# A change to a kernel

A Trainium2 kernel in raw Bass. Each change is traced through the code before it is run; then its result is given, and at the end why.

## The inputs

From the reference program:

~~~python
kernel_name = 'mk_sandwich_d1_jaxref_r8_d82a95'
~~~

The reference program's inputs, by name, type and shape:

~~~text
L0_attn_hidden_states: float32 [2, 1024, 128]
L0_attn_w_q: float32 [128, 128]
L0_attn_w_k: float32 [128, 128]
L0_attn_w_v: float32 [128, 128]
L0_attn_w_b: float32 [128, 4]
L0_attn_conv_q_w: float32 [128, 4]
L0_attn_conv_k_w: float32 [128, 4]
L0_attn_conv_v_w: float32 [128, 4]
L0_attn_fir1: float32 [128, 1]
L0_attn_fir3: float32 [128, 3]
L0_attn_fir7: float32 [128, 7]
L0_attn_fir15: float32 [128, 15]
L0_attn_fir31: float32 [128, 31]
L0_attn_gate_w1: float32 [156, 256]
L0_attn_gate_b1: float32 [256]
L0_attn_gate_w2: float32 [256, 28]
L0_attn_gate_b2: float32 [28]
L0_attn_norm_w: float32 [32]
L0_attn_w_o: float32 [128, 128]
L0_ffn_Wg: float32 [16, 128]
L0_ffn_W1: float32 [16, 128, 128]
L0_ffn_W2: float32 [16, 64, 128]
L0_ffn_Ws1: float32 [128, 256]
L0_ffn_Ws2: float32 [128, 128]
~~~

## The kernel

This version passes the check below. Parts that the changes do not touch are left out, as marked.

~~~python
import concourse.bass as bass
from concourse import mybir
from contextlib import ExitStack
import numpy as np
NB, SEQ, D = 2, 1024, 128
H, DH, C = 4, 32, 32
TILES = 4
TB = SEQ // TILES
TT = NB * TB
NCH = TB // C
G = NB * NCH
A = 4
Q = TB // A
FIRS = (31, 15, 7, 3)
MS = [(k + 3 + 3) // 4 for k in FIRS]
MX = MS[0]
NS = 7
STREAM = (4, 3, 2, 1, 0, 5, 6)
E, HE, HS = 16, 64, 128
PAIRS = E // 2
LN_EPS, L2_EPS, RMS_EPS, GATE_EPS = 1e-5, 1e-6, 1e-5, 0.02
LEVELS = 5
C_ID = 0
C_ONES = 128
C_I32 = 256
C_LOW = 288
C_UP = 320
C_LEV = 352
C_HEAD = 512
C_SEL = 512 + 1024
C_END = C_SEL + PAIRS * 128
# ... lines 32 to 48 left out
def build(nc, x_dram, w_q, w_k, w_v, w_b, conv_q, conv_k, conv_v, fir1, fir3, fir7, fir15, fir31,
          gate_w1, gate_b1, gate_w2, gate_b2, norm_w, w_o, Wg, W1, W2, Ws1, Ws2, consts, out):
    f32, bf16 = mybir.dt.float32, mybir.dt.bfloat16
    ALU, ACT, AX = mybir.AluOpType, mybir.ActivationFunctionType, mybir.AxisListType
    ctx = ExitStack()
    with ctx:
        def sb(name, shape, dt=f32):
            return ctx.enter_context(nc.sbuf_tensor(name, shape, dt))
        def sem(name):
            return ctx.enter_context(nc.semaphore(name))
        cst = sb("cst", [128, C_HEAD])
# ... lines 60 to 72 left out
        wtap = sb("wtap", [128, 3, 4, 128])
# ... lines 74 to 96 left out
        x_all = sb("x_all", [128, TILES, A, 128])
        st = sb("st", [128, A, 6])
        mv = sb("mv", [128, A, 2])
        rs = sb("rs", [128, 3, 2 * A * H])
        rnT = sb("rnT", [2 * A * H, 128])
        spare = sb("spare", [1, 1])
        xn = sb("xn", [128, A, 128])
        xnT = sb("xnT", [128, NB, 3 + TB])
        kqs = sb("kqs", [128, 2, TT])
        vF = sb("vF", [128, TT])
        vP = sb("vP", [128, TT])
        sq = sb("sq", [128, 2, TT])
        kq = sb("kq", [128, G, 2, C])
        beta = sb("beta", [128, TT])
# ... lines 111 to 114 left out
        LT = sb("LT", [128, G, C])
        X = sb("X", [128, G, C])
        XT = sb("XT", [128, G, C])
        M1 = sb("M1", [128, G, C])
# ... lines 119 to 121 left out
        S = sb("S", [128, 2, NB, DH])
# ... lines 123 to 126 left out
        SM = sb("SM", [128, NS, A, H, DH])
# ... lines 128 to 140 left out
        y1 = sb("y1", [128, A, 128])
        x1 = sb("x1", [128, A, 128])
        x2n = y1
# ... lines 144 to 153 left out
        cwT = sb("cwT", [48, TT], bf16)
        zT = oT
        PS = ctx.enter_context(nc.psum_tensor("PS", [128, 8 * 512], f32))
        def bank(i, n=1):
            return PS[:, 512 * i:512 * (i + n)]
        w_in = sem("w_in")
        w_late = sem("w_late")
# ... lines 161 to 165 left out
        toep_ready = sem("toep_ready")
        dve = sem("dve")
        poolc = sem("poolc")
        names = """xn_ready xnT_ps xnT_ready halo qkv_ps beta_ps kq_silu sq_done silu_done vP_done beta_exp
             v4_halo v4_ready ssq_ps rn_ready rnT_ps rnT_ready rnF_ps kq_ready gram_ps x_ready m1_ps m1_ready
             m2_ps T_ready ks_ps r_ready u_ps u_ready ds_ps s_ready o_ps oF_ready fir_ps fir_out vt_ps vt_out
             dt_ps dt_out mix_in stat_ready statT_ps statT_ready hid_ps hid_ready logit_ps z_ready zabs z_exp
# ... lines 173 to 197 left out
        W_IN, W_LATE = 16 * len(early), 16 * len(late)
# ... lines 199 to 245 left out
        def _(eng):
# ... lines 247 to 251 left out
            def tokens_to_features(k):
                if not isinstance(k, int):
                    eng.wait_ge(s["beta_ps"], k)
                    eng.wait_ge(s["hid_ps"], 2 * k)
                eng.activation(xnT[:, :, 0:3], xnT[:, :, TB:TB + 3], ACT.Copy).then_inc(s["halo"], 1)
                eng.wait_ge(s["xnT_ps"], k + 1)
                eng.wait_ge(s["halo"], k + 1)
                eng.activation(xnT[:, :, 3:3 + TB].rearrange("p b (q a) -> p a q b", a=A),
                               bank(0).rearrange("p (a q b) -> p a q b", a=A, b=NB), ACT.Copy).then_inc(s["xnT_ready"], 1)
            def silus(k):
                eng.wait_ge(s["qkv_ps"], k + 1)
                eng.activation(kqs[:, 0, :], bank(1), ACT.Silu)
                eng.activation(kqs[:, 1, :], bank(2), ACT.Silu).then_inc(s["kq_silu"], 1)
                eng.wait_ge(s["kq_silu"], k + 1)
                eng.activation(sq[:, :, :], kqs[:, :, :], ACT.Square).then_inc(s["sq_done"], 1)
                eng.activation(vF[:, :], bank(3), ACT.Silu).then_inc(s["silu_done"], 1)
                eng.activation(vP[:, :].rearrange("p (a q b) -> p b q a", a=A, b=NB),
                               bank(3).rearrange("p (b q a) -> p b q a", a=A, b=NB), ACT.Silu).then_inc(s["vP_done"], 1)
                eng.wait_ge(s["beta_ps"], k + 1)
                eng.activation(beta[:, :], bank(0), ACT.Tanh, scale=0.5).then_inc(s["beta_exp"], 1)
                eng.activation(v4[:, :, 0:8, :], v4[:, :, Q:Q + 8, :], ACT.Copy).then_inc(s["v4_halo"], 1)
                eng.wait_ge(s["silu_done"], k + 1)
                eng.wait_ge(s["v4_halo"], k + 1)
                for h in range(H):
                    for b in range(4):
                        t = eng.activation(v4[32 * b:32 * b + 32, h, 8:8 + Q, :],
                                           vF[32 * h:32 * h + 32, :].rearrange("p (n q a) -> p q n a", n=NB, a=4)[:, :, :, b],
                                           ACT.Copy)
                t.then_inc(s["v4_ready"], 1)
            def scan_u(k, n):
                eng.wait_ge(s["u_ps"], NCH * k + n + 1)
                eng.activation(u[:, :, :], bank(0)[:, 64:128].rearrange("p (b i) -> p b i", b=NB), ACT.Copy).then_inc(s["u_ready"], 1)
            def fir_out(k, h):
                if h == 0 and not isinstance(k, int):
                    eng.wait_ge(s["mixed"], k)
                eng.wait_ge(s["fir_ps"], 4 * k + h + 1)
                eng.activation(SM[:, 0:4, :, h, :],
                               bank((7, 3)[h % 2]).rearrange("p (s a c) -> p s a c", s=4, a=A),
                               ACT.Copy).then_inc(s["fir_out"], 1)
            def v_stream(k):
                eng.wait_ge(s["vt_ps"], k + 1)
                eng.activation(SM[:, 6, :, :, :].rearrange("p a h c -> p (a h c)"), bank(2), ACT.Copy).then_inc(s["vt_out"], 1)
            def delta_stream(k):
                eng.wait_ge(s["dt_ps"], k + 1)
                eng.activation(SM[:, 5, :, :, :].rearrange("p a h c -> p (a h c)"), bank(3), ACT.Copy).then_inc(s["dt_out"], 1)
            def gate_statistics(k):
                eng.wait_ge(s["statT_ps"], k + 1)
                eng.activation(statT.rearrange("s (b q a) -> s a q b", b=NB, a=A),
                               bank(0)[0:NS * H, :].rearrange("s (a q b) -> s a q b", a=A, b=NB),
                               ACT.Copy, scale=1.0 / DH).then_inc(s["statT_ready"], 1)
            def gate(k):
                for i in range(2):
                    eng.wait_ge(s["hid_ps"], 2 * k + i + 1)
                    eng.activation(hid[:, i, :].rearrange("p (a q b) -> p b q a", a=A, b=NB),
                                   bank(4 + i).rearrange("p (b q a) -> p b q a", a=A, b=NB), ACT.Gelu, bias=gb1[:, i:i + 1]).then_inc(s["hid_ready"], 1)
                eng.wait_ge(s["z_ready"], k + 1)
                eng.activation(za[:, :, :], z[:, :, :], ACT.Abs).then_inc(s["zabs"], 1)
                eng.wait_ge(s["zabs"], k + 1)
                eng.activation(ze[:, :, :], za[:, :, :], ACT.Exp, scale=-1.0).then_inc(s["z_exp"], 1)
                eng.wait_ge(s["z_exp"], k + 1)
                eng.activation(zl[:, :, :], ze[:, :, :], ACT.Ln, bias=one[:, :]).then_inc(s["z_ln"], 1)
            def o_features(k):
                eng.wait_ge(s["oT_ps"], k + 1)
                eng.activation(oT[:, :], bank(6), ACT.Copy).then_inc(s["oT_ready"], 1)
            def x2_features(k):
                eng.wait_ge(s["x2T_ps"], k + 1)
                eng.activation(x2T[:, :], bank(6), ACT.Copy).then_inc(s["x2T_ready"], 1)
            def router_exp(k):
                eng.wait_ge(s["re_in"], k + 1)
                eng.activation(re[:, :, :], rrep[:, :, :], ACT.Exp).then_inc(s["re_out"], 1)
            def expert(k, j):
                n = (PAIRS + 1) * k + j
                eng.wait_ge(s["gate_ps"], n + 1)
                if j >= 2:
                    eng.wait_ge(s["h_ready"], n - 1)
                eng.activation(sg[:, j % 2, :], bank(5), ACT.Silu).then_inc(s["sg_ready"], 1)
            def z_features(k):
                eng.wait_ge(s["z_ps"], (PAIRS + 1) * (k + 1))
                eng.activation(zT[:, :], bank(7), ACT.Copy).then_inc(s["zT_ready"], 1)
            def tile(one_, two):
                if two is not None:
                    gate_statistics(two)
                    gate(two)
                if one_ is not None:
                    tokens_to_features(one_)
                    silus(one_)
                if two is not None:
                    o_features(two)
                if one_ is not None:
                    for h in range(3):
                        fir_out(one_, h)
                if two is not None:
                    x2_features(two)
                    expert(two, 0)
                if one_ is not None:
                    fir_out(one_, 3)
                if two is not None:
                    router_exp(two)
                if one_ is not None:
                    v_stream(one_)
                for n in range(NCH):
                    if one_ is not None:
                        scan_u(one_, n)
                    if two is not None:
                        expert(two, n + 1)
                if two is not None:
                    z_features(two)
                if one_ is not None:
                    delta_stream(one_)
# ... lines 361 to 366 left out
        def _(eng):
            cnt = [0]
            base = [0]
            def carry_wait():
                V.memset(spare[0:1, 0:1], 0.0)
            def link(ins):
                cnt[0] += 1
                ins.then_inc(dve, 1)
                eng.wait_ge(dve, base[0] + cnt[0])
            V = nc.vector
            def bc(ap, n=G):
                return ap.unsqueeze(1).to_broadcast([128, n, 32])
            def inv_sqrt(n):
                v, y, t = rs[:, 0, 0:n], rs[:, 1, 0:n], rs[:, 2, 0:n]
                i32 = mybir.dt.int32
                link(V.tensor_scalar(y.bitcast(i32), v.bitcast(i32), 1, None, ALU.logical_shift_right))
                link(V.tensor_scalar(y.bitcast(i32), y.bitcast(i32), -1.0, float(0x5F3759DF), ALU.mult, ALU.add))
                for _ in range(3):
                    link(V.tensor_tensor(t, y, y, ALU.mult))
                    link(V.scalar_tensor_tensor(out=t, in0=t, scalar=-0.5, in1=v, op0=ALU.mult, op1=ALU.mult))
                    link(V.scalar_tensor_tensor(out=y, in0=t, scalar=1.5, in1=y, op0=ALU.add, op1=ALU.mult))
            def layer_norm(src, dst, ready=None, eps_=LN_EPS):
                for a in range(A):
                    t = V.bn_stats(st[:, a, :], src(a))
                link(t)
                carry_wait()
                for a in range(A):
                    t = V.bn_aggr(mv[:, a, :], st[:, a, :])
                link(t)
                link(V.tensor_scalar(rs[:, 0, 0:A], mv[:, :, 1], eps_, None, ALU.add))
                inv_sqrt(A)
                for a in range(A):
                    t = V.tensor_scalar(dst[:, a, :], src(a), mv[:, a, 0:1], rs[:, 1, a:a + 1],
                                        ALU.subtract, ALU.mult)
                if ready is not None:
                    t.then_inc(ready, 1)
                return t
            eng.wait_ge(w_in, W_IN)
            eng.wait_ge(init, 8)
            V.tensor_copy(identb[:, :], ident)
            V.tensor_copy(wb_rep[:, :, :], wb_raw[:, :].unsqueeze(2).to_broadcast([128, H, 32]))
# ... lines 408 to 426 left out
            def feature_groups(ap):
                return ap.rearrange("p (g i) -> p g i", g=G)
            def norm_x(k):
                xk = lambda a: x_all[:, bass.ds(k, 1), a, :].rearrange("p k d -> p (k d)")
                layer_norm(xk, xn, s["xn_ready"])
            def values_and_beta(k):
                eng.wait_ge(s["silu_done"], k + 1)
                V.transpose(vB[:, :, :], feature_groups(vF[:, :]))
                eng.wait_ge(s["beta_exp"], k + 1)
                link(V.tensor_scalar(beta[:, :], beta[:, :], 0.5, 0.5, ALU.mult, ALU.add))
                V.transpose(betaB[:, :, :], feature_groups(beta[:, :]))
            def inverse_norms(k):
                eng.wait_ge(s["ssq_ps"], k + 1)
                link(V.tensor_scalar(rs[:, 0, :], bank(1)[:, 0:2 * A * H], L2_EPS, None, ALU.add))
                inv_sqrt(2 * A * H)
                V.tensor_copy(rs[:, 2, :], rs[:, 1, :]).then_inc(s["rn_ready"], 1)
                eng.wait_ge(s["rnT_ps"], k + 1)
                V.tensor_copy(rnT[:, :], bank(1)[0:2 * A * H, 128:256]).then_inc(s["rnT_ready"], 1)
            def normalise(k):
                eng.wait_ge(s["rnF_ps"], k + 1)
                for i in range(2):
                    t = V.tensor_tensor(kq[:, :, i, :], feature_groups(kqs[:, i, :]), feature_groups(bank(1 + i)), ALU.mult)
                link(t)
                V.transpose(kB[:, :, :], kq[:, :, 0, :]).then_inc(s["kq_ready"], 1)
            def gram_out(k):
                eng.wait_ge(s["gram_ps"], k + 1)
                for f in range(2):
                    gram = bank(1 + f).rearrange("p (g w i) -> p g w i", g=G // 2, w=2)
                    gs = slice(8 * f, 8 * f + 8)
                    V.tensor_tensor(attnT[:, gs, :], gram[:, :, 1, :], bc(up, 8), ALU.mult)
                    t = V.tensor_tensor(tmpB[:, gs, :], gram[:, :, 0, :], bc(low, 8), ALU.mult)
                link(t)
                link(V.tensor_tensor(Lc[:, :, :], tmpB[:, :, :], betaB[:, :, :], ALU.mult))
                link(V.transpose(LT[:, :, :], Lc[:, :, :]))
                link(V.tensor_tensor(M1[:, :, :], Lc[:, :, :], bc(cst[:, C_LEV:C_LEV + 32]), ALU.mult))
                V.tensor_tensor(X[:, :, :], bc(eye32), M1[:, :, :], ALU.subtract).then_inc(s["x_ready"], 2)
                eng.wait_ge(s["x_ready"], 10 * k + 2)
                V.transpose(XT[:, :, :], X[:, :, :])
            def level_a(k, l):
                lev = cst[:, C_LEV + 32 * l:C_LEV + 32 * l + 32]
                for f in range(2):
                    eng.wait_ge(s["m1_ps"], 8 * k + 2 * (l - 1) + f + 1)
                    V.tensor_tensor(M1[:, 8 * f:8 * f + 8, :], bank(1 + f)[:, 0:256].rearrange("p (g i) -> p g i", g=8),
                                    bc(lev, 8), ALU.mult).then_inc(s["m1_ready"], 1)
            def level_b(k, l):
                for f in range(2):
                    gs = slice(8 * f, 8 * f + 8)
                    eng.wait_ge(s["m2_ps"], 8 * k + 2 * (l - 1) + f + 1)
                    V.tensor_tensor(X[:, gs, :], X[:, gs, :], bank(1 + f)[:, 256:512].rearrange("p (g i) -> p g i", g=8),
                                    ALU.subtract).then_inc(s["x_ready"], 1)
                    eng.wait_ge(s["x_ready"], 10 * k + 2 * l + f + 1)
                    if l < LEVELS - 1:
                        V.transpose(XT[:, gs, :], X[:, gs, :])
                    else:
                        link(V.transpose(XT[:, gs, :], X[:, gs, :]))
                        V.tensor_tensor(XT[:, gs, :], XT[:, gs, :], betaB[:, gs, :], ALU.mult).then_inc(s["T_ready"], 1)
            def scan_r(k, n):
                eng.wait_ge(s["ks_ps"], NCH * k + n + 1)
                V.tensor_tensor(r[:, :, :], vB[:, :, :].rearrange("p (b n) i -> p b n i", b=NB)[:, :, n, :],
                                bank(0)[:, 0:64].rearrange("p (b i) -> p b i", b=NB), ALU.subtract).then_inc(s["r_ready"], 1)
# ... lines 487 to 490 left out
            def stats(i):
                return V.tensor_reduce(out=stat[:, :, i, :], in_=SM[:, i, :, :, :], op=ALU.add, axis=AX.X,
                                       apply_absolute_value=True)
# ... lines 494 to 510 left out
            def delta_statistics(k):
                eng.wait_ge(s["dt_out"], k + 1)
                stats(5).then_inc(s["stat_ready"], 1)
            def logits_out(k):
                eng.wait_ge(s["logit_ps"], k + 1)
                V.tensor_tensor(z[:, :, :], bank(7)[:, 0:A * NS * H].rearrange("p (a n) -> p a n", a=A),
                                gb2[:, :, :].rearrange("p s h -> p (s h)").unsqueeze(1).to_broadcast([128, A, NS * H]), ALU.add).then_inc(s["z_ready"], 1)
            def mix(k):
                eng.wait_ge(s["z_ln"], k + 1)
                link(V.scalar_tensor_tensor(out=z[:, :, :], in0=z[:, :, :], scalar=0.0, in1=zl[:, :, :], op0=ALU.max, op1=ALU.add))
                zf = z[:, :, :].rearrange("p a (s h) -> p a s h", s=NS)
                link(V.tensor_scalar(z[:, :, :], z[:, :, :], GATE_EPS, None, ALU.add))
                link(V.tensor_reduce(out=wsum[:, :, :], in_=z[:, :, :].rearrange("p a (s h) -> p a h s", s=NS), op=ALU.add, axis=AX.X))
                link(V.reciprocal(wsum[:, :, :], wsum[:, :, :]))
                link(V.tensor_tensor(wt[:, :, :, :], zf, wsum[:, :, :].unsqueeze(2).to_broadcast([128, A, NS, H]), ALU.mult))
                def weigh(i, dst):
                    return V.tensor_tensor(dst, SM[:, i, :, :, :],
                                           wt[:, :, i, :].unsqueeze(3).to_broadcast([128, A, H, DH]), ALU.mult)
                weigh(0, acc[:, 0, :, :, :])
                link(weigh(1, prod[:, 1, :, :, :]))
                for i in range(1, NS):
                    t = V.tensor_tensor(acc[:, i % 2, :, :, :], acc[:, (i - 1) % 2, :, :, :], prod[:, i % 2, :, :, :], ALU.add)
                    if i < NS - 1:
                        t = weigh(i + 1, prod[:, (i + 1) % 2, :, :, :])
                    link(t)
                o = acc[:, (NS - 1) % 2, :, :, :]
                pr = prod[:, 0, :, :, :]
                link(V.tensor_tensor(pr, o, o, ALU.mult))
                link(V.tensor_reduce(out=ss[:, :, :], in_=pr, op=ALU.add, axis=AX.X))
                link(V.tensor_scalar(rs[:, 0, 0:A * H], ss[:, :, :].rearrange("p a h -> p (a h)"), 1.0 / DH, RMS_EPS, ALU.mult, ALU.add))
                inv_sqrt(A * H)
                V.tensor_tensor(pr, o, rs[:, 1, 0:A * H].rearrange("p (a h) -> p a h", a=A).unsqueeze(3).to_broadcast([128, A, H, DH]), ALU.mult).then_inc(s["mixed"], 1)
            def residual(k):
                eng.wait_ge(s["y_ps"], k + 1)
                link(layer_norm(lambda a: bank(4)[:, 128 * a:128 * a + 128], y1))
                link(V.tensor_tensor(x1[:, :, :], y1[:, :, :], x_all[:, bass.ds(k, 1), :, :].rearrange("p k a d -> p (k a) d"), ALU.add))
                layer_norm(lambda a: x1[:, a, :], x2n, s["x2_ready"])
            def router(k):
                eng.wait_ge(s["router_ps"], k + 1)
                link(V.tensor_copy(rl[:, :, :], bank(6)[:, 0:A * E].rearrange("p (a e) -> p a e", a=A)))
                carry_wait()
                for a in range(A):
                    t = V.max(top8[:, a, :], rl[:, a, :])
                link(t)
                V.tensor_tensor(rrep[:, :, :], rl[:, :, :], top8[:, :, 0:1].to_broadcast([128, A, E]), ALU.subtract).then_inc(s["re_in"], 1)
                V.tensor_copy(want2[:, :, 0:2], top8[:, :, 0:2])
                link(V.memset(want2[:, :, 2:8], 3.0e38))
                carry_wait()
                for a in range(A):
                    t = V.match_replace(out=cwr[:, 0, a, :], in_to_replace=want2[:, a, :], in_values=rl[:, a, :], imm_value=-3.0e38)
                link(t)
                link(V.tensor_tensor(cwr[:, 1, :, :], rl[:, :, :], cwr[:, 0, :, :], ALU.is_gt))
                eng.wait_ge(s["re_out"], k + 1)
                link(V.tensor_reduce(out=rsum[:, :], in_=re[:, :, :], op=ALU.add, axis=AX.X))
                link(V.reciprocal(rsum[:, :], rsum[:, :]))
                link(V.tensor_tensor(cw[:, :, :], re[:, :, :], cwr[:, 1, :, :], ALU.mult))
                link(V.tensor_tensor(cw[:, :, :], cw[:, :, :], rsum[:, :].unsqueeze(2).to_broadcast([128, A, E]), ALU.mult))
                link(V.tensor_copy(cw3[:, :, 0, :], cw[:, :, :]))
                link(V.tensor_tensor(cwr[:, 0, :, :], cw[:, :, :], cw3[:, :, 0, :], ALU.subtract))
                link(V.tensor_copy(cw3[:, :, 1, :], cwr[:, 0, :, :]))
                link(V.tensor_tensor(cwr[:, 1, :, :], cwr[:, 0, :, :], cw3[:, :, 1, :], ALU.subtract))
                V.tensor_copy(cw3[:, :, 2, :], cwr[:, 1, :, :]).then_inc(s["cw_ready"], 1)
                eng.wait_ge(s["cwT_ps"], k + 1)
                V.tensor_copy(cwT[:, :], bank(6)[0:48, 0:256].bitcast(bf16)).then_inc(s["cwT_ready"], 1)
            def weigh_expert(k, j):
                eng.wait_ge(s["sg_ready"], (PAIRS + 1) * k + j + 1)
                if j > 0:
                    eng.wait_ge(s["wts_ps"], PAIRS * k + j)
                    V.tensor_tensor(sc[:, j % 2, :], sg[:, j % 2, :], bank(6), ALU.mult).then_inc(s["sc_ready"], 1)
            def expert_hidden(k, j):
                n = (PAIRS + 1) * k + j
                if j > 0:
                    eng.wait_ge(s["sc_ready"], PAIRS * k + j)
                eng.wait_ge(s["up_ps"], n + 1)
                a_ = sc if j > 0 else sg
                if j >= 2:
                    carry_wait()
                    eng.wait_ge(s["z_ps"], n - 1)
                V.tensor_tensor(hT[:, j % 2, :], a_[:, j % 2, :], bank(4), ALU.mult).then_inc(s["h_ready"], 1)
            def result(k):
                eng.wait_ge(s["yo_ps"], k + 1)
                link(layer_norm(lambda a: bank(6)[:, 128 * a:128 * a + 128], y1))
                V.tensor_tensor(x_all[:, bass.ds(k, 1), :, :].rearrange("p k a d -> p (k a) d"), y1[:, :, :], x1[:, :, :], ALU.add).then_inc(s["y_ready"], 1)
            def tile(at, one_, two):
                base[0], cnt[0] = at, 0
                if one_ is not None:
                    norm_x(one_)
                if two is not None:
                    logits_out(two)
                    mix(two)
                if one_ is not None:
                    values_and_beta(one_)
                    inverse_norms(one_)
                if two is not None:
                    residual(two)
                if one_ is not None:
                    normalise(one_)
                if two is not None:
                    weigh_expert(two, 0)
                    expert_hidden(two, 0)
                    router(two)
                if one_ is not None:
                    gram_out(one_)
                    for l in range(1, LEVELS):
                        level_a(one_, l)
                        level_b(one_, l)
                for n in range(NCH):
                    if one_ is not None:
                        scan_r(one_, n)
                    if two is not None:
                        weigh_expert(two, n + 1)
                    if one_ is not None:
                        scan_s(one_, n)
                    if two is not None:
                        expert_hidden(two, n + 1)
                    if one_ is not None:
                        statistics(one_, n)
                if one_ is not None:
                    delta_out(one_)
                    delta_statistics(one_)
                if two is not None:
                    result(two)
                return cnt[0]
# ... lines 634 to 641 left out
        def _(eng):
            T = nc.tensor
            eng.wait_ge(w_in, W_IN)
            eng.wait_ge(init, 8)
            def mm(o, lhsT, rhs, start=True, stop=True):
                return T.matmul(o, lhsT, rhs, start=start, stop=stop)
# ... lines 648 to 654 left out
            def carry_wait():
                T.matmul(bank(0)[:, 448:480], identb[:, :], identb[:, 0:32], start=True, stop=True)
            def mm4(o, lhsT, rhs, start=True, stop=True):
                for h in range(H):
                    q = slice(32 * h, 32 * h + 32)
                    t = T.matmul(o[q, :], lhsT[q, :], rhs[q, :], start=start, stop=stop, tile_position=(32 * h, 32 * h))
                return t
# ... lines 662 to 665 left out
            def flat(ap):
                return ap.rearrange("p h c -> p (h c)")
            def x_transposes(k):
                eng.wait_ge(s["xn_ready"], k + 1)
                transposes(0, lambda a: xn[:, a, :]).then_inc(s["xnT_ps"], 1)
            def projections(k):
                eng.wait_ge(s["xnT_ready"], k + 1)
                if not isinstance(k, int):
                    eng.wait_ge(s["vt_out"], k)
                    eng.wait_ge(s["dt_out"], k)
                for j, i in enumerate((1, 0, 2)):
                    for tap in range(4):
                        t = mm(bank(1 + j), wtap[:, i, tap, :], xnT[:, :, tap:tap + TB], start=tap == 0, stop=tap == 3)
                t.then_inc(s["qkv_ps"], 1)
                mm(bank(0), flat(wb_rep[:, :, :]), xnT[:, :, 3:3 + TB]).then_inc(s["beta_ps"], 1)
            def square_sums(k):
                eng.wait_ge(s["sq_done"], k + 1)
                for i in range(2):
                    for a in range(A):
                        c = H * (A * i + a)
                        t = mm(bank(1)[:, c:c + H], sq[:, i, 128 * a:128 * a + 128], cst[:, C_ONES:C_ONES + 128:DH])
                t.then_inc(s["ssq_ps"], 1)
            def norm_rows(k):
                eng.wait_ge(s["rn_ready"], k + 1)
                T.transpose(bank(1)[0:2 * A * H, 128:256], rs[:, 2, :], ident).then_inc(s["rnT_ps"], 1)
                eng.wait_ge(s["vP_done"], k + 1)
                eng.wait_ge(s["rnT_ready"], k + 1)
                for i in range(2):
                    for a in range(A):
                        t = mm(bank(1 + i)[:, 128 * a:128 * a + 128], headsel[:, A * i + a, :], rnT[:, :])
                t.then_inc(s["rnF_ps"], 1)
            def grams(k):
                eng.wait_ge(s["kq_ready"], k + 1)
                carry_wait()
                for g in range(G):
                    t = mm4(PS[:, 512 + 64 * g:512 + 64 * g + 64], kq[:, g, 0, :], kq[:, g, :, :].rearrange("p w i -> p (w i)"))
                t.then_inc(s["gram_ps"], 1)
            def level_a(k, l):
                for f in range(2):
                    eng.wait_ge(s["x_ready"], 10 * k + 2 * (l - 1) + f + 1)
                    carry_wait()
                    for g in range(8):
                        t = mm4(bank(1 + f)[:, 32 * g:32 * g + 32], LT[:, 8 * f + g, :], X[:, 8 * f + g, :])
                    t.then_inc(s["m1_ps"], 1)
            def level_b(k, l):
                for f in range(2):
                    eng.wait_ge(s["m1_ready"], 8 * k + 2 * (l - 1) + f + 1)
                    carry_wait()
                    for g in range(8):
                        t = mm4(bank(1 + f)[:, 256 + 32 * g:256 + 32 * g + 32], XT[:, 8 * f + g, :], M1[:, 8 * f + g, :])
                    t.then_inc(s["m2_ps"], 1)
            def fir(k, h):
                if h == 0 and not isinstance(k, int):
                    eng.wait_ge(s["z_ready"], k)
                if h == 0:
                    eng.wait_ge(s["v4_ready"], k + 1)
                if h == 0 and isinstance(k, int):
                    eng.wait_ge(toep_ready, 1)
                if h >= 2:
                    eng.wait_ge(s["fir_out"], H * k + h - 1)
                for m in range(MX):
                    w = 128 * sum(m < x for x in MS)
                    t = mm(bank((7, 3)[h % 2])[:, 0:w], v4[:, h, 8 - m:8 - m + Q, :].rearrange("p q b -> p (q b)"),
                           toep[m][:, h, :, :, :].rearrange("p s a c -> p (s a c)"), start=m == 0, stop=m == MX - 1)
                t.then_inc(s["fir_ps"], 1)
# ... lines 731 to 756 left out
            def v_tokens(k):
                transposes(2, lambda a: vP[:, 128 * a:128 * a + 128]).then_inc(s["vt_ps"], 1)
            def delta_tokens(k):
                eng.wait_ge(s["oF_ready"], k + 1)
                transposes(3, lambda a: oF[:, 128 * a:128 * a + 128]).then_inc(s["dt_ps"], 1)
# ... lines 762 to 777 left out
            def output_projection(k):
                eng.wait_ge(s["mixed"], k + 1)
                transposes(6, lambda a: flat(prod[:, 0, a, :, :])).then_inc(s["oT_ps"], 1)
                eng.wait_ge(s["oT_ready"], k + 1)
                for a in range(A):
                    t = mm(bank(4)[:, 128 * a:128 * a + 128], oT[:, 128 * a:128 * a + 128], wo[:, :])
                t.then_inc(s["y_ps"], 1)
            def router(k):
                eng.wait_ge(s["x2_ready"], k + 1)
                transposes(6, lambda a: x2n[:, a, :]).then_inc(s["x2T_ps"], 1)
                eng.wait_ge(s["x2T_ready"], k + 1)
                for a in range(A):
                    t = mm(bank(6)[:, E * a:E * a + E], x2T[:, 128 * a:128 * a + 128], wgT[:, :])
                t.then_inc(s["router_ps"], 1)
            def router_weights(k):
                eng.wait_ge(s["cw_ready"], k + 1)
                for a in range(A):
                    t = T.transpose(bank(6)[:, 0:256].bitcast(bf16)[:, 128 * a:128 * a + 128],
                                    cw3[:, a, :, :].rearrange("p c e -> p (c e)"), identb[:, :])
                t.then_inc(s["cwT_ps"], 1)
                eng.wait_ge(s["cwT_ready"], k + 1)
            def expert_gate(k, j):
                if j > 0:
                    eng.wait_ge(s["sg_ready"], (PAIRS + 1) * k + j)
                mm(bank(5), flat(w1[:, j - 1, 1, :, :]) if j else ws1[:, HS:2 * HS], x2T[:, :]).then_inc(s["gate_ps"], 1)
            def expert_weights(k, j):
                if j > 1:
                    eng.wait_ge(s["sc_ready"], PAIRS * k + j - 1)
                mm(bank(6), selb[:, j - 1, :], cwT[:, :]).then_inc(s["wts_ps"], 1)
            def expert_up(k, j):
                if j > 0:
                    eng.wait_ge(s["h_ready"], (PAIRS + 1) * k + j)
                mm(bank(4), flat(w1[:, j - 1, 0, :, :]) if j else ws1[:, 0:HS], x2T[:, :]).then_inc(s["up_ps"], 1)
            def expert_down(k, j):
                eng.wait_ge(s["h_ready"], (PAIRS + 1) * k + j + 1)
                mm(bank(7), w2[:, j - 1, :] if j else ws2[:, :], hT[:, j % 2, :],
                   start=j == 0, stop=j == PAIRS).then_inc(s["z_ps"], 1)
            def expert_tokens(k):
                eng.wait_ge(s["zT_ready"], k + 1)
                transposes(6, lambda a: zT[:, 128 * a:128 * a + 128]).then_inc(s["yo_ps"], 1)
            def tile(one_, two):
                if two is not None:
                    hidden(two)
                    logits(two)
                if one_ is not None:
                    x_transposes(one_)
                    projections(one_)
                    square_sums(one_)
                    fir(one_, 0)
                    fir(one_, 1)
                if two is not None:
                    output_projection(two)
                if one_ is not None:
                    norm_rows(one_)
                    fir(one_, 2)
                if two is not None:
                    router(two)
                    expert_gate(two, 0)
                    expert_up(two, 0)
                if one_ is not None:
                    fir(one_, 3)
                if two is not None:
                    router_weights(two)
                if one_ is not None:
                    grams(one_)
                    for l in range(1, LEVELS):
                        level_a(one_, l)
                        level_b(one_, l)
                    eng.wait_ge(s["T_ready"], 2 * one_ + 2)
                    eng.wait_ge(s["fir_out"], H * one_ + H)
                    v_tokens(one_)
                def filler(i):
                    if two is not None and i == 0:
                        expert_weights(two, n + 1)
                        expert_gate(two, n + 1)
                    elif two is not None and i == 1:
                        expert_up(two, n + 1)
                    elif two is not None:
                        expert_down(two, n)
                for n in range(NCH):
                    if one_ is not None:
                        scan(one_, n, filler)
                    else:
                        for i in range(3):
                            filler(i)
                if two is not None:
                    expert_down(two, PAIRS)
                if one_ is not None:
                    delta_tokens(one_)
                if two is not None:
                    expert_tokens(two)
# ... lines 869 to 874 left out
LOOP_STEPS = 119
_INS = ["hidden_states", "w_q", "w_k", "w_v", "w_b", "conv_q_w", "conv_k_w", "conv_v_w", "fir1", "fir3", "fir7",
        "fir15", "fir31", "gate_w1", "gate_b1", "gate_w2", "gate_b2", "norm_w", "w_o"]
_FFN = ["Wg", "W1", "W2", "Ws1", "Ws2"]
def kernel(**inputs):
# ... lines 880 to 888 left out
    for name, a in arrays.items():
        args.append(nc.dram_tensor(name, a.shape, _mybir.dt.from_np(a.dtype), kind="ExternalInput").ap())
    out = nc.dram_tensor("out", (NB, SEQ, D), _mybir.dt.float32, kind="ExternalOutput").ap()
# ... lines 892 to 895 left out
~~~

## The check

Each version is built for the chip and then run in the instruction-level simulator with its race detector on. The run must end, and the outputs must be finite and agree with the reference within bounds. A version can fail by a data race, a semaphore race, a deadlock, NaN or inf, wrong values, a read of memory that it has not written, or a refusal by the build. The simulator fills memory that was never written with NaN and refuses most reads of bytes that still belong to an earlier tile. The race detector takes semaphore waits and drains, with what follows from them, as order. Queue order serves between TensorE's matmuls and transposes, except in the row-tile case below; on another engine it does not order a compute instruction's write after an earlier compute instruction's read, whatever the distance. It also counts as data races, when nothing orders them, two engines on one PSUM bank and 32-partition quadrant, reads included; two matmuls from different row tiles of one tiling mode into one bank and quadrant; and two Pool instructions in which different Q7 cores both read or both write the same 16 partitions, the cores being counted from each operand's start partition. A wait on an engine's compute instruction covers its earlier compute instructions. Most reads of SBUF or PSUM bytes last written under another tensor's name are refused, padding included.

## Change 1, to the kernel above

~~~diff
--- before.py
+++ after.py
@@ -154,6 +154,7 @@
         cwT = sb("cwT", [48, TT], bf16)
         zT = oT
         PS = ctx.enter_context(nc.psum_tensor("PS", [128, 8 * 512], f32))
+        LEVEL_STEPS = 4 * (LEVELS - 1)
         def bank(i, n=1):
             return PS[:, 512 * i:512 * (i + n)]
         w_in = sem("w_in")
@@ -166,7 +167,7 @@
         toep_ready = sem("toep_ready")
         dve = sem("dve")
         poolc = sem("poolc")
-        names = """xn_ready xnT_ps xnT_ready halo qkv_ps beta_ps kq_silu sq_done silu_done vP_done beta_exp
+        names = """xn_ready xnT_ps xnT_ready halo v_ps kq_ps beta_ps kq_silu sq_done silu_done vP_done beta_exp
              v4_halo v4_ready ssq_ps rn_ready rnT_ps rnT_ready rnF_ps kq_ready gram_ps x_ready m1_ps m1_ready
              m2_ps T_ready ks_ps r_ready u_ps u_ready ds_ps s_ready o_ps oF_ready fir_ps fir_out vt_ps vt_out
              dt_ps dt_out mix_in stat_ready statT_ps statT_ready hid_ps hid_ready logit_ps z_ready zabs z_exp
@@ -258,17 +259,11 @@
                 eng.wait_ge(s["halo"], k + 1)
                 eng.activation(xnT[:, :, 3:3 + TB].rearrange("p b (q a) -> p a q b", a=A),
                                bank(0).rearrange("p (a q b) -> p a q b", a=A, b=NB), ACT.Copy).then_inc(s["xnT_ready"], 1)
-            def silus(k):
-                eng.wait_ge(s["qkv_ps"], k + 1)
-                eng.activation(kqs[:, 0, :], bank(1), ACT.Silu)
-                eng.activation(kqs[:, 1, :], bank(2), ACT.Silu).then_inc(s["kq_silu"], 1)
-                eng.wait_ge(s["kq_silu"], k + 1)
-                eng.activation(sq[:, :, :], kqs[:, :, :], ACT.Square).then_inc(s["sq_done"], 1)
+            def values(k):
+                eng.wait_ge(s["v_ps"], k + 1)
                 eng.activation(vF[:, :], bank(3), ACT.Silu).then_inc(s["silu_done"], 1)
                 eng.activation(vP[:, :].rearrange("p (a q b) -> p b q a", a=A, b=NB),
                                bank(3).rearrange("p (b q a) -> p b q a", a=A, b=NB), ACT.Silu).then_inc(s["vP_done"], 1)
-                eng.wait_ge(s["beta_ps"], k + 1)
-                eng.activation(beta[:, :], bank(0), ACT.Tanh, scale=0.5).then_inc(s["beta_exp"], 1)
                 eng.activation(v4[:, :, 0:8, :], v4[:, :, Q:Q + 8, :], ACT.Copy).then_inc(s["v4_halo"], 1)
                 eng.wait_ge(s["silu_done"], k + 1)
                 eng.wait_ge(s["v4_halo"], k + 1)
@@ -278,6 +273,17 @@
                                            vF[32 * h:32 * h + 32, :].rearrange("p (n q a) -> p q n a", n=NB, a=4)[:, :, :, b],
                                            ACT.Copy)
                 t.then_inc(s["v4_ready"], 1)
+            def silus(k):
+                for i in range(2):
+                    eng.wait_ge(s["kq_ps"], 2 * k + i + 1)
+                    eng.activation(kqs[:, i, :], bank(1 + i), ACT.Silu).then_inc(s["kq_silu"], 1)
+                eng.wait_ge(s["kq_silu"], 2 * k + 2)
+                eng.activation(sq[:, :, :], kqs[:, :, :], ACT.Square).then_inc(s["sq_done"], 1)
+                eng.wait_ge(s["beta_ps"], k + 1)
+                eng.activation(beta[:, :], bank(0), ACT.Tanh, scale=0.5).then_inc(s["beta_exp"], 1)
+            def norms_back(k):
+                eng.wait_ge(s["rnT_ps"], k + 1)
+                eng.activation(rnT[:, :], bank(1)[0:2 * A * H, 128:256], ACT.Copy).then_inc(s["rnT_ready"], 1)
             def scan_u(k, n):
                 eng.wait_ge(s["u_ps"], NCH * k + n + 1)
                 eng.activation(u[:, :, :], bank(0)[:, 64:128].rearrange("p (b i) -> p b i", b=NB), ACT.Copy).then_inc(s["u_ready"], 1)
@@ -304,6 +310,7 @@
                     eng.wait_ge(s["hid_ps"], 2 * k + i + 1)
                     eng.activation(hid[:, i, :].rearrange("p (a q b) -> p b q a", a=A, b=NB),
                                    bank(4 + i).rearrange("p (b q a) -> p b q a", a=A, b=NB), ACT.Gelu, bias=gb1[:, i:i + 1]).then_inc(s["hid_ready"], 1)
+            def softplus(k):
                 eng.wait_ge(s["z_ready"], k + 1)
                 eng.activation(za[:, :, :], z[:, :, :], ACT.Abs).then_inc(s["zabs"], 1)
                 eng.wait_ge(s["zabs"], k + 1)
@@ -334,18 +341,20 @@
                     gate(two)
                 if one_ is not None:
                     tokens_to_features(one_)
+                if two is not None:
+                    softplus(two)
+                if one_ is not None:
+                    values(one_)
                     silus(one_)
                 if two is not None:
                     o_features(two)
                 if one_ is not None:
-                    for h in range(3):
+                    norms_back(one_)
+                    for h in range(H):
                         fir_out(one_, h)
                 if two is not None:
                     x2_features(two)
                     expert(two, 0)
-                if one_ is not None:
-                    fir_out(one_, 3)
-                if two is not None:
                     router_exp(two)
                 if one_ is not None:
                     v_stream(one_)
@@ -385,7 +394,7 @@
                     link(V.tensor_tensor(t, y, y, ALU.mult))
                     link(V.scalar_tensor_tensor(out=t, in0=t, scalar=-0.5, in1=v, op0=ALU.mult, op1=ALU.mult))
                     link(V.scalar_tensor_tensor(out=y, in0=t, scalar=1.5, in1=y, op0=ALU.add, op1=ALU.mult))
-            def layer_norm(src, dst, ready=None, eps_=LN_EPS):
+            def moments(src):
                 for a in range(A):
                     t = V.bn_stats(st[:, a, :], src(a))
                 link(t)
@@ -393,14 +402,16 @@
                 for a in range(A):
                     t = V.bn_aggr(mv[:, a, :], st[:, a, :])
                 link(t)
-                link(V.tensor_scalar(rs[:, 0, 0:A], mv[:, :, 1], eps_, None, ALU.add))
-                inv_sqrt(A)
+                link(V.tensor_scalar(rs[:, 0, 0:A], mv[:, :, 1], LN_EPS, None, ALU.add))
+            def scaled(src, dst):
                 for a in range(A):
                     t = V.tensor_scalar(dst[:, a, :], src(a), mv[:, a, 0:1], rs[:, 1, a:a + 1],
                                         ALU.subtract, ALU.mult)
-                if ready is not None:
-                    t.then_inc(ready, 1)
                 return t
+            def layer_norm(src, dst):
+                moments(src)
+                inv_sqrt(A)
+                return scaled(src, dst)
             eng.wait_ge(w_in, W_IN)
             eng.wait_ge(init, 8)
             V.tensor_copy(identb[:, :], ident)
@@ -428,7 +439,7 @@
                 return ap.rearrange("p (g i) -> p g i", g=G)
             def norm_x(k):
                 xk = lambda a: x_all[:, bass.ds(k, 1), a, :].rearrange("p k d -> p (k d)")
-                layer_norm(xk, xn, s["xn_ready"])
+                layer_norm(xk, xn).then_inc(s["xn_ready"], 1)
             def values_and_beta(k):
                 eng.wait_ge(s["silu_done"], k + 1)
                 V.transpose(vB[:, :, :], feature_groups(vF[:, :]))
@@ -440,8 +451,6 @@
                 link(V.tensor_scalar(rs[:, 0, :], bank(1)[:, 0:2 * A * H], L2_EPS, None, ALU.add))
                 inv_sqrt(2 * A * H)
                 V.tensor_copy(rs[:, 2, :], rs[:, 1, :]).then_inc(s["rn_ready"], 1)
-                eng.wait_ge(s["rnT_ps"], k + 1)
-                V.tensor_copy(rnT[:, :], bank(1)[0:2 * A * H, 128:256]).then_inc(s["rnT_ready"], 1)
             def normalise(k):
                 eng.wait_ge(s["rnF_ps"], k + 1)
                 for i in range(2):
@@ -462,16 +471,17 @@
                 V.tensor_tensor(X[:, :, :], bc(eye32), M1[:, :, :], ALU.subtract).then_inc(s["x_ready"], 2)
                 eng.wait_ge(s["x_ready"], 10 * k + 2)
                 V.transpose(XT[:, :, :], X[:, :, :])
-            def level_a(k, l):
-                lev = cst[:, C_LEV + 32 * l:C_LEV + 32 * l + 32]
-                for f in range(2):
-                    eng.wait_ge(s["m1_ps"], 8 * k + 2 * (l - 1) + f + 1)
-                    V.tensor_tensor(M1[:, 8 * f:8 * f + 8, :], bank(1 + f)[:, 0:256].rearrange("p (g i) -> p g i", g=8),
+            def level(k, i):
+                l, f = 1 + i // 4, i % 2
+                gs = slice(8 * f, 8 * f + 8)
+                n = 8 * k + 2 * (l - 1) + f + 1
+                if i % 4 < 2:
+                    lev = cst[:, C_LEV + 32 * l:C_LEV + 32 * l + 32]
+                    eng.wait_ge(s["m1_ps"], n)
+                    V.tensor_tensor(M1[:, gs, :], bank(1 + f)[:, 0:256].rearrange("p (g i) -> p g i", g=8),
                                     bc(lev, 8), ALU.mult).then_inc(s["m1_ready"], 1)
-            def level_b(k, l):
-                for f in range(2):
-                    gs = slice(8 * f, 8 * f + 8)
-                    eng.wait_ge(s["m2_ps"], 8 * k + 2 * (l - 1) + f + 1)
+                else:
+                    eng.wait_ge(s["m2_ps"], n)
                     V.tensor_tensor(X[:, gs, :], X[:, gs, :], bank(1 + f)[:, 256:512].rearrange("p (g i) -> p g i", g=8),
                                     ALU.subtract).then_inc(s["x_ready"], 1)
                     eng.wait_ge(s["x_ready"], 10 * k + 2 * l + f + 1)
@@ -540,11 +550,21 @@
                 link(V.tensor_scalar(rs[:, 0, 0:A * H], ss[:, :, :].rearrange("p a h -> p (a h)"), 1.0 / DH, RMS_EPS, ALU.mult, ALU.add))
                 inv_sqrt(A * H)
                 V.tensor_tensor(pr, o, rs[:, 1, 0:A * H].rearrange("p (a h) -> p a h", a=A).unsqueeze(3).to_broadcast([128, A, H, DH]), ALU.mult).then_inc(s["mixed"], 1)
-            def residual(k):
-                eng.wait_ge(s["y_ps"], k + 1)
-                link(layer_norm(lambda a: bank(4)[:, 128 * a:128 * a + 128], y1))
-                link(V.tensor_tensor(x1[:, :, :], y1[:, :, :], x_all[:, bass.ds(k, 1), :, :].rearrange("p k a d -> p (k a) d"), ALU.add))
-                layer_norm(lambda a: x1[:, a, :], x2n, s["x2_ready"])
+            def residual(k, step):
+                y = lambda a: bank(4)[:, 128 * a:128 * a + 128]
+                x = lambda a: x1[:, a, :]
+                if step == 0:
+                    eng.wait_ge(s["y_ps"], k + 1)
+                    moments(y)
+                elif step == 1 or step == 4:
+                    inv_sqrt(A)
+                elif step == 2:
+                    link(scaled(y, y1))
+                    link(V.tensor_tensor(x1[:, :, :], y1[:, :, :], x_all[:, bass.ds(k, 1), :, :].rearrange("p k a d -> p (k a) d"), ALU.add))
+                elif step == 3:
+                    moments(x)
+                else:
+                    scaled(x, x2n).then_inc(s["x2_ready"], 1)
             def router(k):
                 eng.wait_ge(s["router_ps"], k + 1)
                 link(V.tensor_copy(rl[:, :, :], bank(6)[:, 0:A * E].rearrange("p (a e) -> p a e", a=A)))
@@ -560,6 +580,7 @@
                     t = V.match_replace(out=cwr[:, 0, a, :], in_to_replace=want2[:, a, :], in_values=rl[:, a, :], imm_value=-3.0e38)
                 link(t)
                 link(V.tensor_tensor(cwr[:, 1, :, :], rl[:, :, :], cwr[:, 0, :, :], ALU.is_gt))
+            def router_shares(k):
                 eng.wait_ge(s["re_out"], k + 1)
                 link(V.tensor_reduce(out=rsum[:, :], in_=re[:, :, :], op=ALU.add, axis=AX.X))
                 link(V.reciprocal(rsum[:, :], rsum[:, :]))
@@ -570,6 +591,7 @@
                 link(V.tensor_copy(cw3[:, :, 1, :], cwr[:, 0, :, :]))
                 link(V.tensor_tensor(cwr[:, 1, :, :], cwr[:, 0, :, :], cw3[:, :, 1, :], ALU.subtract))
                 V.tensor_copy(cw3[:, :, 2, :], cwr[:, 1, :, :]).then_inc(s["cw_ready"], 1)
+            def router_rows(k):
                 eng.wait_ge(s["cwT_ps"], k + 1)
                 V.tensor_copy(cwT[:, :], bank(6)[0:48, 0:256].bitcast(bf16)).then_inc(s["cwT_ready"], 1)
             def weigh_expert(k, j):
@@ -591,6 +613,18 @@
                 eng.wait_ge(s["yo_ps"], k + 1)
                 link(layer_norm(lambda a: bank(6)[:, 128 * a:128 * a + 128], y1))
                 V.tensor_tensor(x_all[:, bass.ds(k, 1), :, :].rearrange("p k a d -> p (k a) d"), y1[:, :, :], x1[:, :, :], ALU.add).then_inc(s["y_ready"], 1)
+            def between_levels(k, i):
+                if i < 6:
+                    residual(k, i)
+                elif i == 7:
+                    router(k)
+                elif i == 8:
+                    weigh_expert(k, 0)
+                    expert_hidden(k, 0)
+                elif i == 9:
+                    router_shares(k)
+                elif i == 12:
+                    router_rows(k)
             def tile(at, one_, two):
                 base[0], cnt[0] = at, 0
                 if one_ is not None:
@@ -599,21 +633,15 @@
                     logits_out(two)
                     mix(two)
                 if one_ is not None:
+                    inverse_norms(one_)
                     values_and_beta(one_)
-                    inverse_norms(one_)
-                if two is not None:
-                    residual(two)
-                if one_ is not None:
                     normalise(one_)
-                if two is not None:
-                    weigh_expert(two, 0)
-                    expert_hidden(two, 0)
-                    router(two)
-                if one_ is not None:
                     gram_out(one_)
-                    for l in range(1, LEVELS):
-                        level_a(one_, l)
-                        level_b(one_, l)
+                for i in range(LEVEL_STEPS):
+                    if one_ is not None:
+                        level(one_, i)
+                    if two is not None:
+                        between_levels(two, i)
                 for n in range(NCH):
                     if one_ is not None:
                         scan_r(one_, n)
@@ -673,10 +701,10 @@
                 if not isinstance(k, int):
                     eng.wait_ge(s["vt_out"], k)
                     eng.wait_ge(s["dt_out"], k)
-                for j, i in enumerate((1, 0, 2)):
+                for n, i in ((3, 2), (1, 1), (2, 0)):
                     for tap in range(4):
-                        t = mm(bank(1 + j), wtap[:, i, tap, :], xnT[:, :, tap:tap + TB], start=tap == 0, stop=tap == 3)
-                t.then_inc(s["qkv_ps"], 1)
+                        t = mm(bank(n), wtap[:, i, tap, :], xnT[:, :, tap:tap + TB], start=tap == 0, stop=tap == 3)
+                    t.then_inc(s["v_ps" if n == 3 else "kq_ps"], 1)
                 mm(bank(0), flat(wb_rep[:, :, :]), xnT[:, :, 3:3 + TB]).then_inc(s["beta_ps"], 1)
             def square_sums(k):
                 eng.wait_ge(s["sq_done"], k + 1)
@@ -700,20 +728,18 @@
                 for g in range(G):
                     t = mm4(PS[:, 512 + 64 * g:512 + 64 * g + 64], kq[:, g, 0, :], kq[:, g, :, :].rearrange("p w i -> p (w i)"))
                 t.then_inc(s["gram_ps"], 1)
-            def level_a(k, l):
-                for f in range(2):
+            def level(k, i):
+                l, f = 1 + i // 4, i % 2
+                if i % 4 < 2:
                     eng.wait_ge(s["x_ready"], 10 * k + 2 * (l - 1) + f + 1)
-                    carry_wait()
-                    for g in range(8):
-                        t = mm4(bank(1 + f)[:, 32 * g:32 * g + 32], LT[:, 8 * f + g, :], X[:, 8 * f + g, :])
-                    t.then_inc(s["m1_ps"], 1)
-            def level_b(k, l):
-                for f in range(2):
+                    lhsT, rhs, at, done = LT, X, 0, "m1_ps"
+                else:
                     eng.wait_ge(s["m1_ready"], 8 * k + 2 * (l - 1) + f + 1)
-                    carry_wait()
-                    for g in range(8):
-                        t = mm4(bank(1 + f)[:, 256 + 32 * g:256 + 32 * g + 32], XT[:, 8 * f + g, :], M1[:, 8 * f + g, :])
-                    t.then_inc(s["m2_ps"], 1)
+                    lhsT, rhs, at, done = XT, M1, 256, "m2_ps"
+                carry_wait()
+                for g in range(8):
+                    t = mm4(bank(1 + f)[:, at + 32 * g:at + 32 * g + 32], lhsT[:, 8 * f + g, :], rhs[:, 8 * f + g, :])
+                t.then_inc(s[done], 1)
             def fir(k, h):
                 if h == 0 and not isinstance(k, int):
                     eng.wait_ge(s["z_ready"], k)
@@ -795,13 +821,14 @@
                     t = T.transpose(bank(6)[:, 0:256].bitcast(bf16)[:, 128 * a:128 * a + 128],
                                     cw3[:, a, :, :].rearrange("p c e -> p (c e)"), identb[:, :])
                 t.then_inc(s["cwT_ps"], 1)
-                eng.wait_ge(s["cwT_ready"], k + 1)
             def expert_gate(k, j):
                 if j > 0:
                     eng.wait_ge(s["sg_ready"], (PAIRS + 1) * k + j)
                 mm(bank(5), flat(w1[:, j - 1, 1, :, :]) if j else ws1[:, HS:2 * HS], x2T[:, :]).then_inc(s["gate_ps"], 1)
             def expert_weights(k, j):
-                if j > 1:
+                if j == 1:
+                    eng.wait_ge(s["cwT_ready"], k + 1)
+                else:
                     eng.wait_ge(s["sc_ready"], PAIRS * k + j - 1)
                 mm(bank(6), selb[:, j - 1, :], cwT[:, :]).then_inc(s["wts_ps"], 1)
             def expert_up(k, j):
@@ -824,25 +851,24 @@
                     projections(one_)
                     square_sums(one_)
                     fir(one_, 0)
+                if two is not None:
+                    output_projection(two)
+                if one_ is not None:
+                    norm_rows(one_)
                     fir(one_, 1)
-                if two is not None:
-                    output_projection(two)
-                if one_ is not None:
-                    norm_rows(one_)
+                    grams(one_)
                     fir(one_, 2)
-                if two is not None:
-                    router(two)
-                    expert_gate(two, 0)
-                    expert_up(two, 0)
-                if one_ is not None:
                     fir(one_, 3)
-                if two is not None:
-                    router_weights(two)
-                if one_ is not None:
-                    grams(one_)
-                    for l in range(1, LEVELS):
-                        level_a(one_, l)
-                        level_b(one_, l)
+                for i in range(LEVEL_STEPS):
+                    if one_ is not None:
+                        level(one_, i)
+                    if two is not None and i == 6:
+                        router(two)
+                        expert_gate(two, 0)
+                        expert_up(two, 0)
+                    if two is not None and i == 11:
+                        router_weights(two)
+                if one_ is not None:
                     eng.wait_ge(s["T_ready"], 2 * one_ + 2)
                     eng.wait_ge(s["fir_out"], H * one_ + H)
                     v_tokens(one_)
~~~

### Trace

1. Hunks in order.
- Names: `LEVEL_STEPS` = 16; `qkv_ps` is replaced by `v_ps` and `kq_ps`.
- ACT: `silus` splits into `values` (bank 3) and `silus` (banks 1, 2, 0). `kq_silu` now rises by 2 per tile. `norms_back` takes over the `rnT` copy. `softplus` leaves `gate`. All four `fir_out` calls precede `x2_features`.
- DVE: `layer_norm` splits into `moments`, `inv_sqrt` and `scaled`. `residual` becomes six steps and `router` three parts. Both run inside a 16-step level loop. `inverse_norms` precedes `values_and_beta`.
- PE: projections run in bank order 3, 1, 2. `level` is flattened. `output_projection`, `fir` and `grams` move. `router` goes to i=6 and `router_weights` to i=11. The `cwT_ready` wait moves to `expert_weights`.

2. Projections. The old `enumerate((1, 0, 2))` gave weight 1 to bank 1, 0 to bank 2 and 2 to bank 3; the new pairs give the same. `v_ps` rises once and `kq_ps` twice per tile. For k=0, `silus` waits for 1 then 2; for k=3, for 7 then 8. `kq_silu` reaches 2k+2 before Square reads `kqs`. ACT reads bank 3 while PE writes banks 1 and 2, and bank 1 while PE writes bank 2, so no bank is shared. The beta matmul is still the last reader of `xnT` in `projections`, so the halo's `beta_ps` wait still covers all taps.

3. ACT's own buffers across tiles. Does the earlier `vF` write overtake the old v4 copies that read it? Those end in `v4_ready`, which PE `fir(0)` waits on before the next tile's `v_ps`. The v4 halo write follows `v_ps` too, behind the old `fir` matmuls on PE, whose matmuls complete in program order by the Trainium skill's TensorE page. The next `kqs` write follows `kq_ps`, behind PE's `sq_done` wait. These are closed.

4. `rnT` on ACT. PE transposes `rs[:, 2, :]` into bank 1 after `rn_ready`, whose copy also covers DVE's ssq read. ACT waits `rnT_ps`, reads 32 partitions of bank 1 and raises `rnT_ready`; PE waits for that before writing banks 1 and 2. ScalarE may read PSUM and write SBUF, and the source was just written. DVE lost its `rnT_ps` wait; does the next `rs[:, 2, :]` write race the transpose? `normalise` waits `rnF_ps`, later on PE, which covers it.

5. DVE reorder at the front. `mix` ends with an unlinked read of `rs[:, 1, 0:16]`. `inverse_norms` first writes `rs[:, 0, :]`, whose last readers were linked. That write is itself linked, so its wait covers the `mix` read before `inv_sqrt` writes `rs[:, 1]`. With `two` None, the same link covers `scaled` of `norm_x`. `betaB` is unlinked, but `link(t)` in `normalise` covers it before `gram_out`.

6. Link count against `LOOP_STEPS = 119`. Old `residual`: 3+11+1+1+3+11 = 30. New: 3, 11, 2, 3, 11, 0 = 30. `router` keeps every link across its parts. Levels keep two at l=4. `norm_x` keeps 14. The total is unchanged, so the `dve` bases hold.

7. Residual interleaved with levels. Levels touch M1, X, XT, `cst`, `betaB` and banks 1 and 2; `residual` touches `st`, `mv`, `rs`, `spare`, `y1`, `x1`, `x_all` and bank 4. They are disjoint. Step 2 links `scaled(y, y1)` before the second `moments` rewrites `mv` and `rs`. The `x1` link precedes step 5, which overwrites `y1` as `x2n`. `rs[:, 2]` is not touched.

8. Level order. i=0..3 gives a/f0, a/f1, b/f0, b/f1 of l=1; i=15 gives b/f1 of l=4. This is the old sequence. PE at i=4 waits `x_ready` 10k+3, raised by DVE i=2. PE at i=12 waits 10k+7, raised by DVE i=10. At i=2 PE writes the other half of bank 1 only after `m1_ready` for f0, while DVE may read bank 2. The `XT` transpose that follows `x_ready` is covered by the later `m1_ready`, for which the PE consumer waits.

9. `grams` before `fir(2)`. Its `carry_wait` writes bank 0, which ACT's Tanh reads. DVE waits `beta_exp` in `values_and_beta` before raising `kq_ready`, so the read is over. Gram matmuls fill banks 1 and 2 after `normalise` read them. In `mm4` row tile h writes only quadrant h, so different row tiles never meet in one quadrant. `fir(1)` uses bank 3, whose `vP` reader precedes `v4_ready`. `fir(2)` waits `fir_out` 4k+1 and `fir(3)` 4k+2.

10. Front deadlock trial, one_=k, two=k−1. DVE `norm_x` needs nothing from `two`; PE `x_transposes` follows; ACT `tokens_to_features` finishes; `softplus` gets `z_ready` from `logits_out`; `mix` then gets `z_ln`. PE `fir(0)` gets `z_ready` ≥ k and `v4_ready`. `output_projection` waits `mixed`, then `oT_ready` from `o_features`, which stands before `norms_back` on ACT. `norm_rows` then serves `norms_back`, which precedes `fir_out(0)`. Before it writes SM, `fir_out(0)` waits `mixed` ≥ k. No cycle exists.

11. Level-loop deadlock trial. DVE raises `x2_ready` after level(5); PE level(6) needs only `m1_ready` from DVE level(4), then `router` takes `x2_ready`. ACT has finished all `fir_out` calls, since PE did `fir(3)` before the levels, so `x2_features` answers. DVE i=7 gets `router_ps` and raises `re_in`. DVE i=8 gets `sg_ready` and `up_ps`. ACT `expert(0)` precedes `router_exp`, so `re_out` arrives for DVE i=9, which raises `cw_ready`. PE level(11) needs DVE level(9), and then `router_weights` runs. DVE i=12 level(12) needs PE level(12), which needs DVE level(10); then `cwT_ps` is already given. The loop drains.

12. Banks 4, 5 and 6 there. `expert_up(0)` overwrites bank 4 after `x2_ready`, which covers the `y` reads. Bank 6 is rewritten by `router_weights` after `cw_ready`, later than the `rl` read. Without the wait in `router_weights`, could `expert_weights(1)` overwrite bank 6 before DVE reads `cwT`? Its j==1 branch waits `cwT_ready` ≥ k+1, and j≥2 keeps the old count. Closed.

13. The tile with one_ None: PE runs `output_projection`, then i=6 and i=11; DVE runs steps 0..5, 7, 8, 9, 12. The same chain closes without level waits. The tile with two None has no such parts.

14. `scan`, `scan_s`, `statistics`, `delta_out`, `hidden` and `logits` are partly left out; they stay in their old places. Whether an unprinted line still names `qkv_ps` cannot be seen; all its printed uses are replaced.

15. No fault was found. The riskiest new access is ACT's read of bank 1 in `norms_back`, ordered by `rnT_ps` before it and `rnT_ready` after it. Next is PE's bank 6 write, closed by the moved `cwT_ready` wait. The arithmetic is unchanged, so the forecast is a pass.

Verdict before the run: it passes the check (chance of passing: 88 in 100).

### Result

The version passed the check.

## Why change 1 passed

A near version deadlocked:

~~~text
DeadlockException: Deadlock detected!
simulate(): machine quiescent with 28 timeline(s) still parked — deadlock:
  core 0 I-1056: parked on SemWait { wait: SyncWait { sync_type: semaphore, id: 128, ant_name: Some("rnF_ps"), wait_mode: sem_ge_reg, wait_value: None, wait_reg: Some("DVE_tmp_995") }, receive_overhead_ns: 7 }
  core 0 I-165: parked on SemWait { wait: SyncWait { sync_type: semaphore, id: 147, ant_name: Some("vt_out"), wait_mode: sem_ge_reg, wait_value: None, wait_reg: Some("Pool_tmp_162") }, receive_overhead_ns: 35 }
[cut]
~~~

From that version to this one:

~~~diff
--- before.py
+++ after.py
@@ -347,8 +347,8 @@
                     values(one_)
                     silus(one_)
+                if two is not None:
+                    o_features(two)
+                if one_ is not None:
                     norms_back(one_)
-                if two is not None:
-                    o_features(two)
-                if one_ is not None:
                     for h in range(H):
                         fir_out(one_, h)
@@ -822,5 +822,4 @@
                                     cw3[:, a, :, :].rearrange("p c e -> p (c e)"), identb[:, :])
                 t.then_inc(s["cwT_ps"], 1)
-                eng.wait_ge(s["cwT_ready"], k + 1)
             def expert_gate(k, j):
                 if j > 0:
@@ -828,5 +827,7 @@
                 mm(bank(5), flat(w1[:, j - 1, 1, :, :]) if j else ws1[:, HS:2 * HS], x2T[:, :]).then_inc(s["gate_ps"], 1)
             def expert_weights(k, j):
-                if j > 1:
+                if j == 1:
+                    eng.wait_ge(s["cwT_ready"], k + 1)
+                else:
                     eng.wait_ge(s["sc_ready"], PAIRS * k + j - 1)
                 mm(bank(6), selb[:, j - 1, :], cwT[:, :]).then_inc(s["wts_ps"], 1)
~~~

The easiest break is a wait cycle between TensorE and ScalarE in a tile with both stages. On TensorE `output_projection(two)` stands, as it did before the change, ahead of `norm_rows(one_)` and stops at `eng.wait_ge(s["oT_ready"], k + 1)`. Only `o_features` raises that, so on ScalarE it must stand before `norms_back`, whose `rnT_ps` comes from `norm_rows`. The passing order does this.

In the near version `norms_back` came first: ScalarE waited on `rnT_ps`, TensorE on `oT_ready`, for ever. The message fits: I-1056 waits on `rnF_ps`, the wait in DVE's `normalise`, which `norm_rows` raises at its end. The Pool wait on `vt_out` is likely downstream. The lines of the two stuck queues are cut.

A second cycle lay behind it (not run). `router_weights` at i=11 ended by waiting for `cwT_ready`; DVE raises that in `router_rows` at i=12, after `level(12)`, which needs `m1_ps` from TensorE's `level(12)`, queued behind that wait. The branch `if j == 1:` with the `cwT_ready` wait defers it past the levels and still guards bank 6.

The rule comes from the code: each queue stops at its wait, so crossed waits never end.

On a chip. No chip run of this version is shown, and a pass in the simulator leaves that open.

The trace in hindsight. The forecast was right. Step 10 decided it: it found `o_features` "stands before `norms_back` on ACT", the exact order that the near version lacked. Steps 11 and 12 closed the second cycle and the bank 6 overwrite through the moved `cwT_ready` wait.

One statement of the trace is false: step 7 says that `rs[:, 2]` is not touched, but `inv_sqrt(A)` in steps 1 and 4 of `residual` writes its `t`, which is `rs[:, 2, 0:n]` with n = 4. It does no harm, because the `rnF_ps` wait in `normalise`, earlier on DVE, already covers TensorE's read of `rs[:, 2, :]`. Recounted: old and new `residual` both 30 links, `norm_x` 14, TensorE's i=12 wait 10k+7 raised by DVE i=10.

Step 15 ranked the bank 1 read of `norms_back` above the queue order, though the near run shows the order was the sharper risk. Step 14 left open the unprinted lines, including any leftover `qkv_ps`; the pass settles those for the simulator. Step 13 rested on tile calls that are not printed.

To carry over. When blocks of two pipelined stages are reordered on several engine queues, pair each wait with the block that raises it and check that no two queues each stop at a wait ahead of the block that the other waits for, including waits at the end of a block inside an interleaved loop.
